# A change to a kernel

A Trainium2 kernel in raw Bass. Each change is traced through the code before it is run; then its result is given, and at the end why.

## The inputs

From the reference program:

~~~python
kernel_name = 'mk_adj_resnorm_d4_adj_256_a24c0c'
~~~

The reference program's inputs, by name, type and shape:

~~~text
x: float32 [4096, 256]
adj: int32 [4096, 4096]
L0_gnn_W: float32 [4, 256, 64]
L0_gnn_a: float32 [4, 128, 1]
L1_gnn_W: float32 [256, 256]
L1_gnn_a1: float32 [64]
L1_gnn_a2: float32 [64]
L2_gnn_W: float32 [256, 256]
L2_gnn_a_src: float32 [256, 1]
L2_gnn_a_dst: float32 [256, 1]
L2_gnn_W_bcdt: float32 [256, 384]
L2_gnn_b_bcdt: float32 [384]
L2_gnn_abp_w: float32 [128, 256]
L2_gnn_abp_b: float32 [256]
L2_gnn_cp_w: float32 [128, 1]
L2_gnn_cp_b: float32 [1]
L2_gnn_W_hz: float32 [256, 1024]
L2_gnn_b_hz: float32 [1024]
L2_gnn_out_w: float32 [512, 256]
L2_gnn_out_b: float32 [256]
L2_gnn_fe1_w: float32 [256, 512]
L2_gnn_fe1_b: float32 [512]
L2_gnn_fe_ln_g: float32 [512]
L2_gnn_fe_ln_b: float32 [512]
L2_gnn_fe2_w: float32 [512, 256]
L2_gnn_fe2_b: float32 [256]
L2_gnn_A: float32 [128]
L2_gnn_D: float32 [1]
L2_gnn_g1_w: float32 [512, 512]
L2_gnn_g1_b: float32 [512]
L2_gnn_g_ln_g: float32 [512]
L2_gnn_g_ln_b: float32 [512]
L2_gnn_g2_w: float32 [512, 256]
L2_gnn_g2_b: float32 [256]
L2_gnn_ln_g: float32 [256]
L2_gnn_ln_b: float32 [256]
L3_gnn_W: float32 [256, 256]
L3_gnn_b: float32 [256]
L3_gnn_a: float32 [256, 1]
~~~

## The kernel

This version passes the check below. Parts that the changes do not touch are left out, as marked.

~~~python
from contextlib import ExitStack
import concourse.bass as bass
from concourse import mybir
ds = bass.ds
ALU = mybir.AluOpType
ACT = mybir.ActivationFunctionType
AX = mybir.AxisListType
RMAX = bass.bass_isa.ReduceOp.max
F32 = mybir.dt.float32
BF16 = mybir.dt.bfloat16
FP8 = mybir.dt.float8e4
U8 = mybir.dt.uint8
U32 = mybir.dt.uint32
I32 = mybir.dt.int32
P = 128
N = 4096
F = 256
T = N // P
QT = 4
QUADS = T // QT
H = 4
D = F // H
C = D + 1
PARTS = 3
KW = PARTS * C
GT = 4
GI = GT * P
NG = N // GI
BITS = 8
Q = T // BITS
WORDS = GI // 4
ONE = 0x40404040
BIG = 2.0 ** 60
SLOPES = (0.01, 0.2, 0.2)
# ... lines 35 to 41 stand in the diff
DI = 512
SD = 128
ET = 2
EI = ET * P
# ... lines 46 to 53 stand in the diff
    def enter(self, i, per):
        self.base, self.per, self.local = self.start + i * per, per, 0
    def settle(self):
        self.start += self.local
        self.base, self.local = self.start, 0
# ... lines 59 to 62 left out
    def next(self):
        self.local += 1
        return self.base + self.local
def gnn_kernel(nc, A, out, last_layer=3):
    with ExitStack() as ctx:
        def sb(name, shape, dt=F32):
            return ctx.enter_context(nc.sbuf_tensor(name, shape, dt))
        def sem(name):
            return ctx.enter_context(nc.semaphore(name))
        packed = sb("packed", [P, Q, N // 4], U32)
# ... lines 73 to 78 left out
        edge = rings[:, 0:2 * Q * WORDS].rearrange("p (s q w) -> p s q w", s=2, q=Q)
        pos = ring[:, 0]
        neg = ring[:, 1]
        srow = sb("srow", [P, 2, GI])
        arena = sb("arena", [P, T * F])
        weights = sb("weights", [P, 2, F + 2 * H])
        avec = sb("avec", [P, 2, F])
        bvec = sb("bvec", [P, F])
        scores = sb("scores", [P, 2 * H, T])
        kscores = sb("kscores", [P, H, T])
        kpass = sb("kpass", [P, 2, T])
        emul = sb("emul", [P, 2, H, T])
        cmul = sb("cmul", [P, 2, H, T])
        zrow = sb("zrow", [P, 3, H, T])
        smax = sb("smax", [P, 2, H])
# ... lines 94 to 101 left out
        minus_half, minus_one = exponents[:, 0:1], exponents[:, 1:1 + GT].unsqueeze(2)
        credits = sb("credits", [P, 16])
        ident = sb("ident", [P, P])
# ... lines 105 to 116 stand in the diff
        xT = xT.rearrange("p (t k n) -> p t k n", t=QT, k=2)
        proom = vtmp_pool[:, :, :, :].rearrange("p a n c -> p (a n c)")
        class Room:
            def __init__(self, view):
                self.view, self.at = view, 0
            def take(self, *shape):
                n = 1
                for d in shape:
                    n *= d
                piece = self.view[:, self.at:self.at + n]
                self.at += n
                assert self.at <= self.view.shape[1]
                names = "abc"[:len(shape)]
# ... lines 130 to 142 stand in the diff
        row = {name: room.take(w) for name, w in row_widths.items()}
        hatt, hs2, henh, gate, fused = (room.take(ET, F) for _ in range(5))
        whs = room.take(ET, F)
        room = Room(rroom)
        whT, hsT, uT = room.take(2, EI), room.take(2, EI), room.take(4, EI)
        bcdt, baT = room.take(ET, 3 * SD), room.take(EI)
        room = Room(aroom)
        z_tanh, h_part = room.take(2, EI), room.take(2, EI)
        room = Room(sroom)
        z_part, dt_exp = room.take(2, EI), room.take(ET, SD)
        room = Room(proom)
        ba, c_prod, est, base = room.take(ET, SD), room.take(SD), room.take(3, ET, 16), room.take(ET, F)
        wide_g = Room(sums[:, :, :, :, :].rearrange("p a t k c -> p (a t k c)")).take(ET, DI)
# ... lines 156 to 161 stand in the diff
        attn_dram = nc.dram_tensor("attn_dram", [N, F], F32)[:, :]
        bank = [ctx.enter_context(nc.psum_tensor(f"bank{i}", [P, 512], F32)) for i in range(8)]
        src_dram = [nc.dram_tensor(f"src_dram{l}", [H * T, P], F32)[:, :] for l in range(3)]
# ... lines 165 to 169 left out
        s_packmm = sem("pack_matmul")
        s_packed = sem("packed_stored")
        s_const = sem("constants_made")
        s_dve = sem("dve_chain")
# ... lines 174 to 180 left out
        s_xtps = sem("xt_in_psum")
        s_xt = sem("xt_made")
        s_hps = sem("h_in_psum")
        s_h = sem("h_made")
# ... lines 185 to 189 left out
        s_pmax = sem("partition_max")
        s_max = sem("max_made")
        s_shift = sem("shifts_made")
        s_exps = sem("exps_made")
        s_emul = sem("layer3_weights_made")
        s_vfirst = sem("dve_values_made")
        s_vals = sem("values_made")
        s_srow = [sem("srow_loaded0"), sem("srow_loaded1")]
        s_above = sem("above_made")
        s_sides = sem("sides_made")
        s_unit = sem("unit_multiplied")
        s_sums = sem("sums_made")
# ... lines 202 to 210 stand in the diff
        E.baT_ps, E.baT, E.ab_ps, E.hsT = (sem(n) for n in ("e_baT_in_psum", "e_baT_made", "e_abT_in_psum",
                                                            "e_hsT_made"))
        E.hz_ps, E.z_tanh, E.uT = (sem(n) for n in ("e_hz_in_psum", "e_z_tanh", "e_uT_made"))
        E.out_ps, E.hs2, E.parts = sem("e_out_in_psum"), sem("e_hs2_made"), sem("e_parts_made")
# ... lines 215 to 218 left out
        E.wide_ps, E.var, E.rstd, E.norm = (sem(n) for n in ("e_wide_in_psum", "e_wide_var", "e_wide_rstd",
                                                             "e_wide_normed"))
        E.lin, E.tanh, E.silu = (sem(n) for n in ("e_wide_scaled", "e_wide_tanh", "e_wide_silu"))
        E.T_ps, E.T = sem("e_wideT_in_psum"), sem("e_wideT_made")
        E.fe2_ps, E.henh, E.g2_ps, E.gate_in, E.gate = (sem(n) for n in (
            "e_fe2_in_psum", "e_henh_made", "e_g2_in_psum", "e_gate_in", "e_gate_tanh"))
        E.fused, E.fvar, E.frstd, E.fnorm, E.x = (sem(n) for n in (
            "e_fused", "e_fused_var", "e_fused_rstd", "e_fused_normed", "e_x_made"))
        block = ctx.enter_context(nc.Block())
        SUMS = NG * H + 1
        @block.sync
        def _(sp):
# ... lines 231 to 259 left out
            def score_rows(l):
                sp.wait_ge(s_src, l + 1)
                sp.dma_start(src_dram[l], srcT[:, :]).then_inc(s_srcst, 16)
                sp.wait_ge(s_srcst, 16 * (l + 1))
                flat = src_dram[l].rearrange("a b -> (a b)")
                def load(slot, grp):
                    sp.dma_start(srow[:, slot, :], flat[ds(grp * GI, GI)].partition_broadcast(P))\
                        .then_inc(s_srow[slot], 16)
# ... lines 268 to 273 stand in the diff
                    load(1, 1)
                    with sp.Fori(0, PACKING // 2) as gg:
                        for slot in range(2):
                            for i in range(GT):
                                load_adj(gg * (2 * GT) + (PACKED_FIRST + slot * GT + i))
                            load_next(gg + 1, slot)
                    first = 1 + PACKING // 2
# ... lines 281 to 310 stand in the diff
                    sp.dma_start(r, src.partition_broadcast(P)).then_inc(E.rows, 16)
# ... lines 312 to 317 stand in the diff
                    sp.wait_ge(E.parts, g)
                    load_attention(g)
            sp.dma_start(x[:, :, :], A["x"].rearrange("(t p) f -> p t f", p=P)).then_inc(s_x, 16)
            load_weights(0)
            for half in range(2):
                sp.dma_start(adj_in[:, half, :], A["adj"][0:P, half * 2048:(half + 1) * 2048])\
                    .then_inc(s_adj[half], 16)
            with sp.Fori(1, PACKED_FIRST) as t:
# ... lines 326 to 337 stand in the diff
                sp.wait_ge(s_xmade, q * QT + (T * (last_layer + 1) + QT))
                sp.dma_start(out[ds(q * (QT * P), QT * P), :].rearrange("(t p) f -> p t f", p=P),
                             x[:, ds(q * QT, QT), :]).then_inc(s_out, 16)
            sp.wait_ge(s_out, 16 * QUADS)
        loaded_weights = [16 * 10, 16 * 19, 16 * 22, 16 * 25]
        def value_parts(eng, chain, vtmp, kind, j0, n, p, slot):
# ... lines 344 to 354 left out
            eng.tensor_tensor(rest, big, part[0], ALU.subtract).then_inc(chain.sem, 1)
# ... lines 356 to 360 left out
            return eng.tensor_tensor(part[2], rest, part[1], ALU.subtract)
        VALUE_LINKS = 4
        @block.gpsimd
# ... lines 364 to 371 stand in the diff
                               base=0, pattern=[[-1, P]], channel_multiplier=1).then_inc(s_pool, 1)
            pool.wait_ge(s_pool, chain.next())
# ... lines 374 to 392 left out
            def stage_x():
                pool.wait_ge(s_x, 16)
                with pool.Fori(0, QUADS) as q:
                    pool.wait_ge(s_xtps, q * 2 + 1)
# ... lines 397 to 403 stand in the diff
                if l < 3:
                    pool.wait_ge(s_exps, l + 1)
                else:
                    pool.wait_ge(s_emul, 1)
                with pool.Fori(0, POOL_CHUNKS[l]) as c:
                    chain.enter(c, VALUE_LINKS)
# ... lines 410 to 419 stand in the diff
                    pool.tensor_tensor(quot[:, 0], sums[:, par, :, 0, :], c[0], ALU.mult)
                    pool.tensor_tensor(quot[:, 1], sums[:, par, :, 1, :], c[1], ALU.mult)\
# ... lines 422 to 424 left out
                    pool.tensor_tensor(quot[:, 2], quot[:, 0], quot[:, 1], ALU.add).then_inc(s_pool, 1)
# ... lines 426 to 444 left out
                done.then_inc(s_quot, 1)
            def attention(l):
                kinds = 2 if l < 3 else 1
                per_group = VALUE_LINKS * kinds + (3 if l < 3 else 2)
# ... lines 449 to 455 stand in the diff
                            chain.enter(g, links)
                            if p < H - 1:
                                for kind in range(kinds):
                                    made = value_parts(pool, chain, vtmp_pool, kind, g * GT, GT, p + 1, 1 - p % 2)
                                made.then_inc(s_vals, 1)
                            quotient(l, p, g, par)
                    chain.leave(NG)
                if l < 3:
                    return
                quotient(3, H - 1, 0, 0)
                quotient(3, H - 1, 1, 1)
                make_rstd(4, 0)
                chain.settle()
                with pool.Fori(1, NG // 2) as gg:
                    chain.enter(gg - 1, 2 * (2 + 1))
                    for par in range(2):
                        quotient(3, H - 1, gg * 2 + par, par)
                        make_rstd(4, gg * 2 + (par - 1))
                chain.leave(NG // 2 - 1)
                make_rstd(4, QUADS - 1)
                chain.settle()
            def rstd(stats, waits, at, signal):
                pool.wait_ge(waits, at)
                pool.nop(nofuse=True)
                pool.tensor_scalar(stats[:, 8:9], stats[:, 7:8], EPS, None, ALU.add).then_inc(s_pool, 1)
                pool.wait_ge(s_pool, chain.next())
# ... lines 482 to 488 stand in the diff
                        pool.wait_ge(E.norm, at + (t + 1))
                        pool.tensor_tensor(tiles[:, t, :], tiles[:, t, :], row[gain], ALU.mult).then_inc(s_pool, 1)
                        pool.wait_ge(s_pool, chain.next())
                        pool.tensor_tensor(tiles[:, t, :], tiles[:, t, :], row[shift], ALU.add).then_inc(E.lin, 1)
# ... lines 493 to 534 left out
            for l in range(last_layer + 1):
                if l == 3:
                    dense2()
                if l > 0:
                    rstd_of_quads(l)
# ... lines 540 to 547 stand in the diff
                rstd_of_quads(last_layer + 1)
        @block.scalar
        def _(act):
            def dense(l, q):
                for half in range(2):
                    act.wait_ge(s_xtps, q * 2 + (l * 2 * QUADS + half + 2))
                    act.activation(xT[:, 2 * half:2 * half + 2].rearrange("p t k n -> p (t k n)"), bank[half][:, :],
                                   ACT.Copy).then_inc(s_xt, 1)
# ... lines 556 to 571 left out
            def elu_exp(q):
                act.wait_ge(s_elumin, q + 1)
                act.activation(ex, low, ACT.Exp).then_inc(s_eluexp, 1)
            def stats(l):
                if l < 3:
                    act.wait_ge(s_srcps, l + 1)
# ... lines 578 to 584 stand in the diff
                else:
                    act.activation(emul[:, 0, 0, :], emul[:, 0, 0, :], ACT.Exp).then_inc(s_exps, 1)
            def attention(l):
                with act.Fori(0, H // 2) as pp:
                    for slot in range(2):
                        p = pp * 2 + slot
                        act.activation(kpass[:, slot:slot + 1, :], kscores[:, ds(p, 1), :], ACT.Copy)\
                            .then_inc(s_kpass, 1)
                        act.wait_ge(s_kpass, p + (l * H + 1))
                        act.nop(nofuse=True)
                        with act.Fori(0, NG // 2) as gg:
                            for par in range(2):
                                act.wait_ge(s_srow[par], (p * (NG // 2) + gg + (l * H * NG // 2 + 1)) * 16)
                                act.nop(nofuse=True)
                                for k in range(BITS):
                                    act.wait_ge(s_sides, (p * NG + gg * 2) * BITS
                                                + (l * H * UNITS + par * BITS + k - 1 + CREDIT))
                                    act.nop(nofuse=True)
                                    for q in range(Q):
                                        last = act.activation(
# ... lines 605 to 610 stand in the diff
                    for t in range(ET):
                        act.wait_ge(E.T_ps, at + (t + 1))
                        act.activation(wideT[:, t].rearrange("p k n -> p (k n)"), bank[(7, 5)[t]][:, :],
                                       ACT.Copy, scale=scale).then_inc(E.T, 1)
                def tanhs(at, out_tiles, tiles):
                    for t in range(ET):
                        act.wait_ge(E.lin, at + (t + 1))
                        act.activation(out_tiles[t], tiles[:, t, :], ACT.Tanh, scale=0.5).then_inc(E.tanh, 1)
# ... lines 619 to 666 left out
            for l in range(last_layer + 1):
# ... lines 668 to 680 left out
                    tanh_rows(QUADS - 1)
                else:
# ... lines 683 to 690 stand in the diff
                with act.Fori(0, QUADS) as q:
                    elu_exp(q)
        @block.tensor
        def _(pe):
            def dense(l, q):
                for half in range(2):
                    for i in (2 * half, 2 * half + 1):
                        pe.wait_ge(s_xmade, q * QT + (l * T + i + 1))
# ... lines 699 to 710 left out
            def pack(t):
                for half in range(2):
# ... lines 713 to 721 left out
                    last.then_inc(s_packmm, 1)
            def src_rows(l):
                pe.wait_ge(s_h, T * (l + 1) + 1)
                pe.transpose(bank[4][:, 0:P], scores[:, 0:H, :].rearrange("p h t -> p (h t)"), ident[:, :])\
# ... lines 726 to 732 stand in the diff
                        first, final = (k == 0 and q == 0), (k == BITS - 1 and q == Q - 1)
                        for it in range(GT):
                            acc = bank[GT * par + it]
                            rows = slice(it * P, (it + 1) * P)
# ... lines 737 to 744 left out
                    last.then_inc(s_unit, 1)
                    if packing is not None and k % 2 == 0:
                        pack(packing + k // 2)
            def one_pass(l, slot, p):
                pe.wait_ge(s_vals, p * NG + (values_before(l) + POOL_CHUNKS[l]))
# ... lines 750 to 760 stand in the diff
                            one_pass(l, slot, pp * 2 + slot)
                    return
                pe.wait_ge(s_vals, POOL_CHUNKS[0])
                for begin, end in ((0, PACKING), (PACKING, NG)):
                    with pe.Fori(begin, end) as g:
                        pe.wait_ge(s_sums, g + 2)
                        pe.nop(nofuse=True)
                        group(0, 0, 0, g, g * GT + PACKED_FIRST if begin == 0 else None)
# ... lines 769 to 774 stand in the diff
                    for k in range(len(lhsT)):
                        last = pe.matmul(dst, lhsT[k], rhs[k], start=(k == 0), stop=(k == len(lhsT) - 1))
                    return last
                def rows(m, t):
# ... lines 779 to 790 left out
                def step(i, new, old):
# ... lines 792 to 851 left out
                    if new:
# ... lines 853 to 859 left out
                        for t in range(ET):
                            pe.wait_ge(E.T, T_count(i, 2) + (t + 1))
# ... lines 862 to 864 left out
                with pe.Fori(1, EG) as i:
                    step(i, True, True)
# ... lines 867 to 873 stand in the diff
                    dense2()
                pe.wait_ge(s_wfix, l + 1)
                with pe.Fori(0, QUADS) as q:
                    dense(l, q)
                    if l == 0:
# ... lines 879 to 885 stand in the diff
        def _(dve):
            chain = Chain(s_dve)
            def fold_weights(l):
                dve.wait_ge(s_w, loaded_weights[l])
                for k in range(2):
                    for s in range(2):
                        if l < 3:
                            product = prod[:, s, :]
                            dve.tensor_tensor(product, weights[:, k, 0:F], avec[:, s, :], ALU.mult).then_inc(s_dve, 1)
                            dve.wait_ge(s_dve, chain.next())
                            col = F + s * H
                            if l < 2:
                                dve.tensor_reduce(weights[:, k, col:col + H],
                                                  product.rearrange("p (h d) -> p h d", h=H), AX.X, ALU.add)\
# ... lines 900 to 909 stand in the diff
                for half in range(2):
                    dve.wait_ge(s_adj[half], (t + 1) * 16)
                    dve.wait_ge(s_packmm, t * 2 + (half + 1))
                    dve.tensor_scalar(adj_bf[:, half, :], adj_in[:, half, :], 0, None, ALU.is_gt)\
                        .then_inc(s_adjbf, 1)
            def store_packed(t):
                for half in range(2):
                    dve.wait_ge(s_packmm, t * 2 + (half + 1 + CREDIT))
# ... lines 918 to 992 left out
            def tanh_in(q):
                dve.wait_ge(s_h, q * QT + (3 * T + 1 + QT))
                dve.tensor_tensor(low, h[:, ds(q * QT, QT), :], bvec[:, :].unsqueeze(1).to_broadcast([P, QT, F]),
                                  ALU.add).then_inc(s_tanhin, 1)
            def tanh_scores(q):
                dve.wait_ge(s_tanh, q + 1)
                dve.tensor_tensor(low, ex, avec[:, 0:1, :].to_broadcast([P, QT, F]), ALU.mult).then_inc(s_dve, 1)
                dve.wait_ge(s_dve, chain.next())
                dve.tensor_reduce(scores[:, H, ds(q * QT, QT)], low, AX.X, ALU.add).then_inc(s_dve, 1)
                dve.wait_ge(s_dve, chain.next())
            def rest_of_first_values(l):
                with dve.Fori(POOL_CHUNKS[l], FIRST_CHUNKS) as c:
# ... lines 1005 to 1011 stand in the diff
                    dve.wait_ge(s_h, T * (l + 1) + 1)
                src, dst = scores[:, 0:H, :], scores[:, H:H + n, :]
                dve.tensor_reduce(smax[:, 0, 0:n], dst, AX.X, ALU.max).then_inc(s_pmax, 1)
                dve.wait_ge(s_max, l + 1)
                top = smax[:, 1, 0:n].unsqueeze(2).to_broadcast([P, n, T])
                shifted = dve.tensor_tensor(emul[:, 0, 0:n, :], dst, top, ALU.subtract)
                if l == 3:
                    shifted.then_inc(s_shift, 1)
                    dve.tensor_scalar(zrow[:, 0, 0, :], scores[:, 0, :], 0.0, None, ALU.not_equal).then_inc(s_dve, 1)
# ... lines 1021 to 1040 left out
                dve.tensor_scalar(kscores[:, :, :], dst, BIG, None, ALU.mult).then_inc(s_shift, 1)
                chain.settle()
                dve.wait_ge(s_exps, l + 1)
                with dve.Fori(0, FIRST_CHUNKS) as c:
                    chain.enter(c, VALUE_LINKS + 1)
                    value_parts(dve, chain, vtmp_dve, 1, c * CHUNK, CHUNK, 0, 0).then_inc(s_dve, 1)
                    dve.wait_ge(s_dve, chain.next())
                chain.leave(FIRST_CHUNKS)
# ... lines 1049 to 1065 stand in the diff
                    dve.nop(nofuse=True)
                    for i in range(QT):
                        last = dve.bn_stats(lnst[:, i, 0:6], x[:, ds(q * QT + i, 1), :].squeeze(1))
# ... lines 1069 to 1081 left out
            def group(l, g, gg, par, banks_before, packing=None, norm=None):
                if norm is None:
                    chain.enter(g, LINKS[l])
# ... lines 1085 to 1091 stand in the diff
                    if l == 3:
                        dve.wait_ge(s_unit, unit - 1 + CREDIT)
                        dve.tensor_scalar(edge[:, r], words, shift[0], ONE, shift[1], ALU.bitwise_and)\
                            .then_inc(s_sides, 1)
                    else:
# ... lines 1097 to 1099 left out
                        dve.wait_ge(s_above, unit + 1)
# ... lines 1101 to 1117 left out
            def attention(l):
                if l == 0:
                    for begin, end in ((0, PACKING // 2), (PACKING // 2, NG // 2)):
                        with dve.Fori(begin, end) as gg:
                            for par in range(2):
                                group(0, gg * 2 + par, gg, par, 0,
                                      gg * (2 * GT) + (PACKED_FIRST + par * GT) if begin == 0 else None)
                    evacuate(0, 0, 1, NG)
                    group(0, NG, 0, 0, None)
                    group(0, NG + 1, 0, 1, 0)
                    one_pass(0, 1, 1)
                    with dve.Fori(2, H) as p:
                        one_pass(0, p)
                elif l < 3:
                    with dve.Fori(0, H) as p:
                        one_pass(l, p)
                else:
                    with dve.Fori(0, H - 1) as p:
                        one_pass(l, p)
                    last_pass = (H - 1) * NG
                    for par in range(2):
                        group(3, last_pass + par, 0, par, 1 - par)
                    with dve.Fori(1, NG // 2) as gg:
                        for par in range(2):
                            group(3, gg * 2 + (last_pass + par), gg, par, 1 - par, norm=gg * 2 + (par - 2))
                    chain.leave(NG - 2)
                    evacuate(3, 1, 1, H * NG)
                    for q in (QUADS - 2, QUADS - 1):
                        for k in range(BITS):
                            output_norm(q, k)
                    chain.settle()
                    return
                if LINKS[l]:
# ... lines 1151 to 1156 stand in the diff
                dve.wait_ge(s_dve, chain.next())
                dve.tensor_scalar(ecol[:, 24:25], c_cp, 1.0, None, ALU.add).then_inc(s_dve, 1)
                dve.wait_ge(s_dve, chain.next())
                dve.tensor_scalar(c_d_twice, c_d, 2.0, None, ALU.mult)
                dve.tensor_scalar(c_hz_half, c_hz[:, 4:8], 0.5, None, ALU.mult).then_inc(E.ready, 1)
# ... lines 1162 to 1164 left out
                def stats(tile, st, signal):
                    n = tile.shape[-1]
                    dve.bn_stats(st[:, 0:6], tile).then_inc(s_dve, 1)
                    dve.wait_ge(s_dve, chain.next())
                    dve.nop(nofuse=True)
                    dve.bn_aggr(st[:, 6:8], st[:, 0:6]).then_inc(signal, 1)
# ... lines 1171 to 1286 left out
            dve.memset(credits[:, 2:3], 0.0).then_inc(s_sums, 1)
            for l in range(last_layer + 1):
                if l == 3:
                    dense2()
                fold_weights(l)
                if l == 0:
# ... lines 1293 to 1305 stand in the diff
    import numpy as _np
# ... lines 1307 to 1320 left out
~~~

## The check

Each version is built for the chip and then run in the instruction-level simulator with its race detector on. The run must end, and the outputs must be finite and agree with the reference within bounds. A version can fail by a data race, a semaphore race, a deadlock, NaN or inf, wrong values, a read of memory that it has not written, or a refusal by the build. The simulator fills memory that was never written with NaN and refuses most reads of bytes that still belong to an earlier tile. The race detector takes semaphore waits and drains, with what follows from them, as order. Queue order serves between TensorE's matmuls and transposes, except in the row-tile case below; on another engine it does not order a compute instruction's write after an earlier compute instruction's read, whatever the distance. It also counts as data races, when nothing orders them, two engines on one PSUM bank and 32-partition quadrant, reads included; two matmuls from different row tiles of one tiling mode into one bank and quadrant; and two Pool instructions in which different Q7 cores both read or both write the same 16 partitions, the cores being counted from each operand's start partition. A wait on an engine's compute instruction covers its earlier compute instructions. Most reads of SBUF or PSUM bytes last written under another tensor's name are refused, padding included.

## Change 1, to the kernel above

~~~diff
--- before.py
+++ after.py
@@ -35,7 +35,7 @@
 EPS = 1e-5
 CHUNK = 8
 FIRST_CHUNKS = T // CHUNK
-POOL_CHUNKS = {0: 3, 1: 3, 2: 3, 3: 1}
+POOL_CHUNKS = {0: 3, 1: 3, 3: 1}
 UNITS = NG * BITS
 PACKED_FIRST = QUADS
 PACKING = (T - PACKED_FIRST) // GT
@@ -46,8 +46,15 @@
 EG = T // ET
 CREDIT = 2
 NORM_LINKS = {1: 4, 2: 2, 3: 1, 4: 2}
+TURN = {0: 0, 1: 1, 3: 2}
 def values_before(l):
-    return sum(POOL_CHUNKS[m] + (H - 1) * NG for m in range(l))
+    return sum(POOL_CHUNKS[m] + (H - 1) * NG for m in TURN if m < l)
+def first_values_until(l):
+    return sum(FIRST_CHUNKS - POOL_CHUNKS[m] for m in TURN if m <= l)
+B2 = 1.0 - SLOPES[2]
+UP, DOWN = 2.0 ** 80, 2.0 ** -80
+ROW_CAP, COL_CAP = 90.0, 70.0
+VW = F + 1
 class Chain:
     def __init__(self, sem):
         self.sem, self.start, self.local, self.base = sem, 0, 0, 0
@@ -105,12 +112,14 @@
         powers = sb("powers", [P, BITS, P], BF16)
         adj_in = arena[:, 0:4096].bitcast(I32).rearrange("p (s n) -> p s n", s=2)
         adj_bf = arena[:, 4096:6144].bitcast(BF16).rearrange("p (s n) -> p s n", s=2)
-        attn2 = arena[:, :].rearrange("p (t f) -> p t f", f=F)
         packed_bytes = packed[:, :, :].bitcast(U8)
         vroom = values[:, :, :, :].rearrange("p s t c -> p (s t c)").bitcast(F32)
         rroom = rings[:, :].bitcast(F32)
         aroom = above[:, :, :, :].rearrange("p s q n -> p (s q n)").bitcast(F32)
         sroom = srow[:, :, :].rearrange("p s n -> p (s n)")
+        attn_out = rroom[:, CHUNK * 2 * C:CHUNK * 2 * C + 2 * GT * F].rearrange("p (o t f) -> p o t f", o=2, t=GT)
+        v2 = vroom[:, 0:T * VW].rearrange("p (q k c) -> p q k c", q=Q, k=BITS)
+        w2 = vroom[:, T * VW:T * VW + 2 * Q * GI].rearrange("p (r q n) -> p r q n", r=2, q=Q)
         tiles_room = vroom[:, T * KW:]
         low, ex, xs, xT = (tiles_room[:, i * QT * F:(i + 1) * QT * F] for i in range(4))
         low, ex, xs = (m.rearrange("p (t f) -> p t f", t=QT) for m in (low, ex, xs))
@@ -130,13 +139,14 @@
                 if len(shape) == 1:
                     return piece
                 return piece.rearrange(f"p ({' '.join(names)}) -> p {' '.join(names)}", **dict(zip(names, shape)))
-        room = Room(vroom)
+        room = Room(arena[:, :])
         m_fe1, m_fe2 = room.take(2, DI), room.take(4, F)
         m_bcdt, m_abp = room.take(2, 3 * SD), room.take(F)
         m_hz, m_out = room.take(2, 2 * DI), room.take(4, F)
-        m_g1, m_g2 = room.take(4, DI), room.take(4, F)
+        m_g1 = room.take(4, DI)
+        room = Room(vroom)
+        m_g2 = room.take(4, F)
         wide, wide_tanh, wideT = room.take(ET, DI), room.take(ET, DI), room.take(ET, 4, P)
-        room = Room(arena[:, :])
         row_widths = {"b_bcdt": 3 * SD, "cp_w": SD, "out_b": F, "fe1_b": DI, "fe_ln_g": DI, "fe_ln_b": DI,
                       "fe2_b": F, "g1_b": DI, "g_ln_g": DI, "g_ln_b": DI, "g2_b": F, "ln_g": F, "ln_b": F,
                       "A": SD}
@@ -156,6 +166,8 @@
         wide_g_tanh = [powers[:, :, :].bitcast(F32).rearrange("p k n -> p (k n)")[:, 0:DI],
                        quot[:, :, :, :].rearrange("p a t c -> p (a t c)")[:, 0:DI]]
         ecol = sb("ecol", [P, 32])
+        inv2 = sb("inv2", [P, 2, GT])
+        f2, q2 = cmul[:, 0, 0, :], cmul[:, 1, 0, :]
         c_abp, c_hz, c_hz_half = ecol[:, 0:2], ecol[:, 2:10], ecol[:, 10:14]
         c_d, c_cp, top_dt, sum_dt, inv_dt, one_c = (ecol[:, i:i + 1] for i in (14, 15, 16, 18, 20, 22))
         c_d_twice = ecol[:, 28:29]
@@ -202,9 +214,16 @@
         s_quot = sem("quotients_made")
         s_out = sem("out_stored")
         s_kpass = sem("pass_scores_made")
+        s2_row = sem("l2_row_shifted")
+        s2_rowexp = sem("l2_row_exp")
+        s2_w = sem("l2_weights_made")
+        s2_unit = sem("l2_unit_multiplied")
+        s2_inv = sem("l2_sums_inverted")
+        s2_out = sem("l2_quotients_made")
+        s2_stored = [sem("l2_rows_stored0"), sem("l2_rows_stored1")]
         class E:
             pass
-        E.weights, E.rows, E.stored = sem("e_weights_loaded"), sem("e_rows_loaded"), sem("e_attention_stored")
+        E.weights, E.rows = sem("e_weights_loaded"), sem("e_rows_loaded")
         E.hatt, E.whs, E.ready = sem("e_attention_loaded"), sem("e_wh_staged"), sem("e_constants_ready")
         E.whT_ps, E.whT = sem("e_whT_in_psum"), sem("e_whT_made")
         E.bc_ps, E.top, E.exp, E.ba = (sem(n) for n in ("e_bcdt_in_psum", "e_dt_max", "e_dt_exp", "e_ba_made"))
@@ -268,6 +287,10 @@
                 def load_next(gg, slot):
                     sp.wait_ge(s_above, (gg * 2 + (l * H * NG + slot - 1)) * BITS)
                     load(slot, gg * 2 + slot)
+                if l == 2:
+                    load(0, 0)
+                    load(1, 1)
+                    return load
                 first = 0
                 if l == 0:
                     load(0, 0)
@@ -281,30 +304,28 @@
                 with sp.Fori(first, H * NG // 2) as gg:
                     for slot in range(2):
                         load_next(gg, slot)
-            def dense2():
-                def store(begin, end):
-                    sp.dma_start(attn_dram[:, begin:end].rearrange("(t p) f -> p t f", p=P),
-                                 attn2[:, :, begin:end]).then_inc(E.stored, 16)
+            def dense2(load_row):
                 def load(*matrices):
                     for name, m in matrices:
                         sp.dma_start(m, A[f"L2_gnn_{name}"].rearrange("(k p) f -> p k f", p=P))\
                             .then_inc(E.weights, 16)
-                sp.wait_ge(s_quot, 3 * H * NG - NG + CREDIT)
-                store(0, F - D)
-                sp.wait_ge(s_vals, values_before(3))
-                sp.wait_ge(s_unit, (3 * H - 1) * UNITS + CREDIT)
-                load(("W_bcdt", m_bcdt), ("fe1_w", m_fe1), ("W_hz", m_hz), ("fe2_w", m_fe2), ("out_w", m_out))
-                sp.wait_ge(s_quot, 3 * H * NG + CREDIT)
-                store(F - D, F)
-                sp.wait_ge(s_unit, 3 * H * UNITS + CREDIT)
-                load(("g1_w", m_g1), ("g2_w", m_g2))
+                load(("W_bcdt", m_bcdt), ("fe1_w", m_fe1), ("W_hz", m_hz), ("fe2_w", m_fe2), ("out_w", m_out),
+                     ("g1_w", m_g1))
                 sp.dma_start(m_abp, A["L2_gnn_abp_w"]).then_inc(E.weights, 16)
+                for g in range(NG):
+                    if g + 2 < NG:
+                        sp.wait_ge(s2_w, (g + 1) * BITS)
+                        load_row(g % 2, g + 2)
+                    sp.wait_ge(s2_out, g + 1 + CREDIT)
+                    sp.dma_start(attn_dram[g * GI:(g + 1) * GI, :].rearrange("(t p) f -> p t f", p=P),
+                                 attn_out[:, g % 2]).then_inc(s2_stored[g % 2], 16)
+                sp.wait_ge(s2_unit, UNITS + CREDIT)
+                load(("g2_w", m_g2))
                 for name, c in (("abp_b", c_abp), ("b_hz", c_hz)):
                     sp.dma_start(c, A[f"L2_gnn_{name}"].rearrange("(c p) -> p c", p=P),
                                  allow_slow_non_contiguous=True).then_inc(E.rows, 16)
                 for name, c in (("D", c_d), ("cp_b", c_cp)):
                     sp.dma_start(c, A[f"L2_gnn_{name}"].partition_broadcast(P)).then_inc(E.rows, 16)
-                sp.wait_ge(E.stored, 32)
                 for name, r in row.items():
                     src = A[f"L2_gnn_{name}"]
                     src = src[:, 0] if name == "cp_w" else src
@@ -312,6 +333,8 @@
                 def load_attention(g):
                     sp.dma_start(hatt, attn_dram[ds(g * EI, EI), :].rearrange("(t p) f -> p t f", p=P))\
                         .then_inc(E.hatt, 16)
+                for stored in s2_stored:
+                    sp.wait_ge(stored, 16 * (NG // 2))
                 load_attention(0)
                 with sp.Fori(1, EG) as g:
                     sp.wait_ge(E.T_ps, g * (3 * ET) - 2 * ET + ET)
@@ -326,12 +349,12 @@
                 load_adj(t)
             for l in range(4):
                 if l < 3:
-                    score_rows(l)
+                    load_row = score_rows(l)
                 if l < min(3, last_layer):
                     sp.wait_ge(s_h, T * (l + 1) + 1)
                     load_weights(l + 1)
                 if l == 2:
-                    dense2()
+                    dense2(load_row)
                 if l == last_layer:
                     break
             with sp.Fori(0, QUADS) as q:
@@ -364,8 +387,8 @@
         def _(pool):
             chain = Chain(s_pool)
             pool.memset(exponents[:, 1:1 + GT], -1.0)
-            for i, signal in enumerate((s_quot, s_quot)):
-                pool.memset(credits[:, i:i + 1], 0.0).then_inc(signal, 1)
+            for i, signal in enumerate((s_quot, s_quot, s2_out, s2_out)):
+                pool.memset(credits[:, 12 + i:13 + i], 0.0).then_inc(signal, 1)
             pool.memset(ident[:, :], 0.0).then_inc(s_pool, 1)
             pool.wait_ge(s_pool, chain.next())
             pool.affine_select(out=ident[:, :], in_=ident[:, :], compare_op=ALU.not_equal, fill=1.0,
@@ -397,7 +420,7 @@
                     pool.nop(nofuse=True)
                     pool.tensor_copy(xs, x[:, ds(q * QT, QT), :]).then_inc(s_xmade, QT)
             def global_max(l):
-                n = H if l < 3 else 1
+                n = H if l < 2 else 1
                 pool.wait_ge(s_pmax, l + 1)
                 pool.partition_all_reduce(smax[:, 1, 0:n], smax[:, 0, 0:n], P, RMAX).then_inc(s_max, 1)
             def first_values(l):
@@ -410,10 +433,9 @@
                     value_parts(pool, chain, vtmp_pool, 0, c * CHUNK, CHUNK, 0, 0).then_inc(s_vals, 1)
                 chain.leave(POOL_CHUNKS[l])
             def quotient(l, p, g, par):
-                target = attn2 if l == 2 else h
-                pool.wait_ge(s_sums, p * NG + g + (l * SUMS + 3))
+                pool.wait_ge(s_sums, p * NG + g + (TURN[l] * SUMS + 3))
                 pool.nop(nofuse=True)
-                dst = target[:, ds(g * GT, GT), ds(p * D, D)]
+                dst = h[:, ds(g * GT, GT), ds(p * D, D)]
                 if l < 3:
                     c = [cmul[:, s, ds(p, 1), ds(g * GT, GT)].rearrange("p a n -> p n a")
                          .to_broadcast([P, GT, C]) for s in range(2)]
@@ -449,7 +471,7 @@
                 for p in range(H if l < 3 else H - 1):
                     links = per_group - (0 if p < H - 1 else VALUE_LINKS * kinds)
                     if p < H - 1:
-                        pool.wait_ge(s_unit, p * UNITS + (CREDIT + l * H * UNITS))
+                        pool.wait_ge(s_unit, p * UNITS + (CREDIT + TURN[l] * H * UNITS))
                     with pool.Fori(0, NG // 2) as gg:
                         for par in range(2):
                             g = gg * 2 + par
@@ -482,7 +504,6 @@
                 pool.nop(nofuse=True)
                 pool.tensor_tensor(stats[:, 9:10], stats[:, 8:9], minus_half, ALU.pow).then_inc(signal, 1)
             def dense2():
-                pool.wait_ge(E.stored, 32)
                 pool.wait_ge(E.rows, 16 * (4 + len(row)))
                 def scale_wide(at, tiles, gain, shift):
                     for t in range(ET):
@@ -540,8 +561,9 @@
                 else:
                     stage_x()
                 global_max(l)
-                first_values(l)
-                attention(l)
+                if l != 2:
+                    first_values(l)
+                    attention(l)
             if last_layer == 2:
                 dense2()
             if last_layer < 3:
@@ -578,7 +600,10 @@
                     act.activation(srcT[:, :], bank[4][:, 0:P], ACT.Copy).then_inc(s_src, 1)
                 act.wait_ge(s_shift, l + 1)
                 e, c = (m[:, :, :, :].rearrange("p k h t -> p k (h t)") for m in (emul, cmul))
-                if l < 3:
+                if l == 2:
+                    act.activation(emul[:, 1, 0, :], emul[:, 1, 0, :], ACT.Exp)
+                    act.activation(emul[:, 0, 0, :], emul[:, 0, 0, :], ACT.Exp, scale=0.5).then_inc(s_exps, 1)
+                elif l < 3:
                     act.activation(e[:, 1], e[:, 0], ACT.Exp, scale=SLOPES[l])
                     act.activation(e[:, 0], e[:, 0], ACT.Exp)
                     act.activation(c, c, ACT.Exp).then_inc(s_exps, 1)
@@ -605,6 +630,22 @@
                                             above[:, k % 2, q, :], srow[:, par, :], ACT.Relu, scale=BIG,
                                             bias=kpass[:, slot, q * BITS + k:q * BITS + k + 1], saturate=False)
                                     last.then_inc(s_above, 1)
+            def row_exp(g):
+                act.wait_ge(s2_row, g + 1)
+                act.activation(srow[:, g % 2, :], srow[:, g % 2, :], ACT.Exp, scale=B2 / 2).then_inc(s2_rowexp, 1)
+            def attention2():
+                row_exp(0)
+                for g in range(NG):
+                    if g + 1 < NG:
+                        row_exp(g + 1)
+                    if g >= 2:
+                        act.wait_ge(s2_stored[g % 2], 16 * (g // 2))
+                    act.wait_ge(s2_inv, g + 1)
+                    act.nop(nofuse=True)
+                    for it in range(GT):
+                        last = act.activation(attn_out[:, g % 2, it, :], bank[GT * (g % 2) + it][:, 0:F], ACT.Copy,
+                                              scale=inv2[:, g % 2, it:it + 1])
+                    last.then_inc(s2_out, 1)
             def dense2():
                 act.wait_ge(E.ready, 1)
                 def copy_T(at, scale):
@@ -683,8 +724,10 @@
                     with act.Fori(0, QUADS) as q:
                         dense(l, q)
                 stats(l)
-                if l < 3:
+                if l < 2:
                     attention(l)
+                elif l == 2:
+                    attention2()
             if last_layer == 2:
                 dense2()
             if last_layer == 0:
@@ -726,7 +769,7 @@
                     .then_inc(s_srcps, 1)
             def group(l, slot, par, at, packing=None):
                 for k in range(BITS):
-                    pe.wait_ge(s_sides, at * BITS + (l * H * UNITS + k + 1 + CREDIT))
+                    pe.wait_ge(s_sides, at * BITS + (TURN[l] * H * UNITS + k + 1 + CREDIT))
                     pe.nop(nofuse=True)
                     for q in range(Q):
                         v = values[:, slot, q * BITS + k, :]
@@ -750,11 +793,11 @@
                 pe.nop(nofuse=True)
                 with pe.Fori(0, NG // 2) as gg:
                     for par in range(2):
-                        pe.wait_ge(s_sums, p * NG + gg * 2 + (l * SUMS + par + 1))
+                        pe.wait_ge(s_sums, p * NG + gg * 2 + (TURN[l] * SUMS + par + 1))
                         pe.nop(nofuse=True)
                         group(l, slot, par, p * NG + gg * 2 + par)
             def attention(l):
-                pe.wait_ge(s_vfirst, sum(FIRST_CHUNKS - POOL_CHUNKS[m] for m in range(l + 1)))
+                pe.wait_ge(s_vfirst, first_values_until(l))
                 if l > 0:
                     with pe.Fori(0, H // 2) as pp:
                         for slot in range(2):
@@ -769,6 +812,20 @@
                 pe.wait_ge(s_sums, NG + 2)
                 for p in range(1, H):
                     one_pass(0, p % 2, p)
+            def attention2():
+                with pe.Fori(0, NG // 2) as gg:
+                    for par in range(2):
+                        pe.wait_ge(s2_out, gg * 2 + (par - 1 + CREDIT))
+                        pe.nop(nofuse=True)
+                        for k in range(BITS):
+                            pe.wait_ge(s2_w, gg * (2 * BITS) + (par * BITS + k + 1))
+                            pe.nop(nofuse=True)
+                            for q in range(Q):
+                                for it in range(GT):
+                                    last = pe.matmul(bank[GT * par + it][:, 0:VW],
+                                                     w2[:, k % 2, q, it * P:(it + 1) * P], v2[:, q, k, :],
+                                                     start=(k == 0 and q == 0), stop=(k == BITS - 1 and q == Q - 1))
+                            last.then_inc(s2_unit, 1)
             def dense2():
                 pe.wait_ge(E.weights, 16 * 8)
                 def product(dst, lhsT, rhs):
@@ -867,7 +924,7 @@
                 step(EG, False, True)
             pe.wait_ge(s_const, 2)
             pe.wait_ge(s_x, 16)
-            for i, signal in enumerate((s_unit, s_unit, s_packmm, s_packmm, s_xtps)):
+            for i, signal in enumerate((s_unit, s_unit, s_packmm, s_packmm, s_xtps, s2_unit, s2_unit)):
                 pe.transpose(bank[i][:, 0:P], ident[:, :], ident[:, :]).then_inc(signal, 1)
             for l in range(last_layer + 1):
                 if l == 3:
@@ -879,7 +936,10 @@
                         pack(q)
                 if l < 3:
                     src_rows(l)
-                attention(l)
+                if l == 2:
+                    attention2()
+                else:
+                    attention(l)
             if last_layer == 2:
                 dense2()
         @block.vector
@@ -900,10 +960,9 @@
                                     .then_inc(s_dve, 1)
                                 dve.wait_ge(s_dve, chain.next())
                             else:
-                                for hd in range(H):
-                                    dve.tensor_reduce(weights[:, k, col + hd:col + hd + 1], product,
-                                                      AX.X, ALU.add).then_inc(s_dve, 1)
-                                    dve.wait_ge(s_dve, chain.next())
+                                dve.tensor_reduce(weights[:, k, col:col + 1], product,
+                                                  AX.X, ALU.add).then_inc(s_dve, 1)
+                                dve.wait_ge(s_dve, chain.next())
                 chain.settle()
                 dve.memset(credits[:, 8 + l:9 + l], 0.0).then_inc(s_wfix, 1)
             def convert(t):
@@ -1005,7 +1064,73 @@
                     chain.enter(c - POOL_CHUNKS[l], VALUE_LINKS)
                     value_parts(dve, chain, vtmp_dve, 0, c * CHUNK, CHUNK, 0, 0).then_inc(s_vfirst, 1)
                 chain.leave(FIRST_CHUNKS - POOL_CHUNKS[l])
-                dve.wait_ge(s_vfirst, sum(FIRST_CHUNKS - POOL_CHUNKS[m] for m in range(l + 1)))
+                dve.wait_ge(s_vfirst, first_values_until(l))
+            def stats2():
+                dve.wait_ge(s_h, T * 3 + 1)
+                dve.tensor_reduce(smax[:, 0, 0:1], scores[:, H:H + 1, :], AX.X, ALU.max).then_inc(s_pmax, 1)
+                dve.wait_ge(s_max, 3)
+                dve.nop(nofuse=True)
+                dve.tensor_scalar(emul[:, 0, 0, :], scores[:, H, :], smax[:, 1, 0:1], None, ALU.subtract)\
+                    .then_inc(s_dve, 1)
+                dve.wait_ge(s_dve, chain.next())
+                dve.tensor_scalar(emul[:, 1, 0, :], emul[:, 0, 0, :], -B2 / 2, COL_CAP, ALU.mult, ALU.min)\
+                    .then_inc(s_shift, 1)
+                shift_row(0, 0)
+                dve.wait_ge(s_exps, 3)
+                dve.nop(nofuse=True)
+                dve.scalar_tensor_tensor(out=q2, in0=emul[:, 1, 0, :], scalar=DOWN, in1=emul[:, 1, 0, :],
+                                         op0=ALU.mult, op1=ALU.mult)
+                dve.scalar_tensor_tensor(out=f2, in0=emul[:, 0, 0, :], scalar=UP, in1=emul[:, 0, 0, :],
+                                         op0=ALU.mult, op1=ALU.mult).then_inc(s_dve, 1)
+                dve.wait_ge(s_dve, chain.next())
+                dve.tensor_copy(v2[:, :, :, F:VW], f2.rearrange("p (q k) -> p q k", q=Q).unsqueeze(3))
+                square_row(0, 0)
+            def shift_row(g, par):
+                dve.wait_ge(s_srow[par], (g // 2 + (H * NG + 1)) * 16)
+                dve.nop(nofuse=True)
+                dve.tensor_scalar(srow[:, par, :], srow[:, par, :], smax[:, 1, 0:1], ROW_CAP, ALU.add, ALU.min)\
+                    .then_inc(s2_row, 1)
+            def square_row(g, par):
+                dve.wait_ge(s2_rowexp, g + 1)
+                dve.nop(nofuse=True)
+                dve.scalar_tensor_tensor(out=srow[:, par, :], in0=srow[:, par, :], scalar=DOWN, in1=srow[:, par, :],
+                                         op0=ALU.mult, op1=ALU.mult).then_inc(s_dve, 1)
+                dve.wait_ge(s_dve, chain.next())
+            def invert2(g, par):
+                dve.wait_ge(s2_unit, (g + 1) * BITS + CREDIT)
+                for it in range(GT):
+                    last = dve.reciprocal(inv2[:, par, it:it + 1], bank[GT * par + it][:, F:VW])
+                last.then_inc(s2_inv, 1)
+            def attention2():
+                for g in range(NG):
+                    par = g % 2
+                    for k in range(BITS):
+                        unit = g * BITS + k
+                        r = k % 2
+                        shift = (6 - k, ALU.logical_shift_left) if k <= 6 else (1, ALU.logical_shift_right)
+                        if g == 0:
+                            f = f2.rearrange("p (q k) -> p q k", q=Q)[:, :, k:k + 1].to_broadcast([P, Q, F])
+                            dve.tensor_tensor(v2[:, :, k, 0:F], h[:, :, :].rearrange("p (q k) f -> p q k f", q=Q)[:, :, k, :],
+                                              f, ALU.mult)
+                        dve.tensor_scalar(edge[:, r], packed[:, :, g * WORDS:(g + 1) * WORDS], shift[0], ONE, shift[1],
+                                          ALU.bitwise_and).then_inc(s_dve, 1)
+                        dve.wait_ge(s_dve, chain.next())
+                        dve.wait_ge(s2_unit, unit - 1 + CREDIT)
+                        dve.nop(nofuse=True)
+                        for q in range(Q):
+                            last = dve.scalar_tensor_tensor(out=w2[:, r, q, :], in0=srow[:, par, :],
+                                                            scalar=q2[:, q * BITS + k:q * BITS + k + 1],
+                                                            in1=edge[:, r, q, :].bitcast(FP8),
+                                                            op0=ALU.max, op1=ALU.mult)
+                        last.then_inc(s2_w, 1)
+                        if k == 1 and g > 0:
+                            invert2(g - 1, 1 - par)
+                        if k == 3 and g + 1 < NG:
+                            shift_row(g + 1, 1 - par)
+                        if k == 5 and g + 1 < NG:
+                            square_row(g + 1, 1 - par)
+                invert2(NG - 1, 1)
+                chain.settle()
             def stats(l):
                 n = H if l < 3 else 1
                 if l < 3:
@@ -1049,17 +1174,17 @@
                 rest_of_first_values(l)
             def evacuate(l, half, slot, count):
                 kinds = 2 if l < 3 else 1
-                dve.wait_ge(s_unit, count * BITS + (l * H * UNITS + CREDIT))
-                dve.wait_ge(s_quot, count + (l * H * NG + CREDIT - 1))
+                dve.wait_ge(s_unit, count * BITS + (TURN[l] * H * UNITS + CREDIT))
+                dve.wait_ge(s_quot, count + (TURN[l] * H * NG + CREDIT - 1))
                 for it in range(GT):
                     parts = bank[GT * half + it][:, 0:kinds * KW].rearrange("p (k a c) -> p k c a", k=kinds, a=PARTS)
                     last = dve.tensor_reduce(sums[:, slot, it, 0:kinds, :], parts, AX.X, ALU.add)
                 last.then_inc(s_sums, 1)
-            LINKS = {0: 2 * BITS, 1: 2 * BITS, 2: 2 * BITS, 3: 0}
+            LINKS = {0: 2 * BITS, 1: 2 * BITS, 3: 0}
             def output_norm(q, k):
                 xq, hq = (m[:, ds(q * QT, QT), :] for m in (x, h))
                 if k == 2:
-                    dve.wait_ge(s_quot, q + (4 * H * NG - NG + 1 + CREDIT))
+                    dve.wait_ge(s_quot, q + (3 * H * NG - NG + 1 + CREDIT))
                     dve.tensor_tensor(xq, xq, hq, ALU.add).then_inc(s_dve, 1)
                 elif k == 3:
                     dve.wait_ge(s_dve, chain.next())
@@ -1085,7 +1210,7 @@
                 else:
                     chain.enter(norm, 2)
                 for k in range(BITS):
-                    unit = g * BITS + (l * H * UNITS + k)
+                    unit = g * BITS + (TURN[l] * H * UNITS + k)
                     r = k % 2
                     shift = (6 - k, ALU.logical_shift_left) if k <= 6 else (1, ALU.logical_shift_right)
                     words = packed[:, :, ds(gg * (2 * WORDS) + par * WORDS, WORDS)]
@@ -1151,6 +1276,8 @@
                     chain.leave(H * NG)
                 evacuate(l, 1, 1, H * NG)
             def dense2():
+                for stored in s2_stored:
+                    dve.wait_ge(stored, 16 * (NG // 2))
                 dve.wait_ge(E.rows, 16 * (4 + len(row)))
                 dve.tensor_tensor(row["b_bcdt"][:, 2 * SD:], row["b_bcdt"][:, 2 * SD:], row["A"], ALU.add)\
                     .then_inc(s_dve, 1)
@@ -1293,13 +1420,18 @@
                     with dve.Fori(0, QUADS) as t:
                         pack(t)
                 else:
-                    dve.wait_ge(s_quot, l * H * NG + CREDIT)
+                    if l < 3:
+                        dve.wait_ge(s_quot, l * H * NG + CREDIT)
                     between(l)
-                stats(l)
-                attention(l)
+                if l == 2:
+                    stats2()
+                    attention2()
+                else:
+                    stats(l)
+                    attention(l)
             if last_layer == 2:
                 dense2()
-            if last_layer < 3:
+            if last_layer < 2:
                 dve.wait_ge(s_quot, (last_layer + 1) * H * NG + CREDIT)
                 between(last_layer + 1)
 def kernel(**inputs):
~~~

### Trace

1. Inventory, in diff order.
 - Tables: `POOL_CHUNKS` loses layer 2. `TURN`, `first_values_until`, exponent scales and caps, and `VW`=257 arrive.
 - Views: `attn2` goes. `attn_out` lies in `rings`, and `v2` and `w2` in `values`. Matrices move to `arena`, rows and tiles to `values`. `inv2`, `f2` and `q2` are new.
 - Semaphores: `s2_*` added, `E.stored` removed.
 - SP: two initial row loads, a static store loop, new wait placement.
 - Pool: credits at columns 12 to 15, one maximum in layer 2, no values or quotients there, one dense2 wait removed.
 - ACT: half-exponent exps, row exps, scaled copies out of PSUM.
 - PE: fp32 group matmuls and two extra credit transposes.
 - DVE: one score column folded, `stats2`, `attention2`, `TURN` offsets, new dense2 waits.

2. Do the views fit? The two slots of `values` follow from `tiles_room` starting at T*KW = 6240 floats, so 12480 floats if the slots are equal. `v2` takes 32*257 = 8224 and `w2` 2*4*512 = 4096, ending at 12320. The arena matrices are 1024+1024+768+256+2048+1024+2048 = 8192, exactly T*F. The new vroom chain is `m_g2` 1024, wides 3072, rows 4992, five tiles 2560, `whs` 512: 12160. `attn_out` spans 1040 to 3088 in `rroom`; the rings declaration is left out, though `edge` ends at 1024, below it.

3. Row scores. `fold_weights(2)` writes only `col` for each s. The other score columns keep finite old values, so the transpose of `scores[:, 0:H]` reads nothing unwritten. Head 0 occupies the first T rows of `src_dram[2]`, so `flat[grp*512...]` covers 0 to 4095. Slots got 16 loads in each of layers 0 and 1; the next brings `s_srow` to 33*16, matching `(g // 2 + (H * NG + 1)) * 16` at g=0. At g=7 it asks 36*16, the fourth load of slot 1.

4. Is `srow` overwritten early? The load for g+2 waits `s2_w >= (g+1)*BITS`, signalled after DVE's last multiply of group g, and that multiply follows the exp and the squaring. The first loads follow `s_src >= 3`, an ACT instruction after all of ACT's layer 1 reads. The slot is free at both times.

5. `stats2`. `emul[:,0,0]` is written and waited, then `emul[:,1,0]` raises `s_shift` to 3. ACT exponentiates both and raises `s_exps` to 3. DVE makes `q2`, then `f2` with `s_dve`, and waits; that wait covers `q2` too. `smax[:,1]` is waited through `s_max >= 3`. Old `cmul` readers are covered by `s_quot >= 2*H*NG + CREDIT`.

6. The arithmetic. The weight exp(max(z, 0.2z)) divided by exp(0.2 s) is exp(d)*max(exp(0.8s), exp(-0.8d)). With the top shifted, row and `q2` carry DOWN, and `f2` carries UP. The q cap gives e^140*2^-80, near 2^122, finite; `(x*DOWN)*x` keeps the intermediate small. The row cap gives about 2^24. The edge byte 0x40 is a common factor in numerator and column 256, so it cancels. Bits k=0..6 shift left by 6-k and k=7 shifts right by 1. Values agree at ordinary score sizes.

7. Edge slot reuse: `edge[:, r]` is written before the `s2_unit` wait. Does unit 2's write race with unit 0's reads on DVE? Unit 1's edge write was issued after unit 0's multiplies and was waited through `chain.next()`, and that wait covers earlier DVE instructions. For `w2`, unit 0 asks `s2_unit` 1, unit 1 asks 2, unit 2 asks 3 (unit 0 multiplied), and unit 63 asks 64, which is unit 61. Slot parity holds.

8. `v2`. The column copy and the `v2[:, :, k, 0:F]` writes of g=0 precede the `s2_w` of their unit, and PE waits gg*16+par*8+k+1. `v2` overlies low/ex and `w2` overlies xs/xT; the stated `s_h >= 97` comes after the dense transposes and products that consumed xs/xT.

9. PSUM, groups 0, 1, 2, 7. PE waits `s2_out` of g+1: 1 and 2 are credits, 3 means group 0 copied, 8 means groups 0 to 5 copied. DVE inverts g-1 at k=1 after `s2_unit >= g*8+2`, while PE is on the other four banks. ACT reads after `s2_inv >= g+1`, so never beside the reciprocal. The outputs have 257 fp32, under the 512 that the Trainium skill's PSUM page allows one bank. Each group starts afresh with `start` in its own bank.

10. `inv2` reuse at g=2: `s2_unit >= 26` needs PE group 2, which needed `s2_out >= 3`, so ACT's reads of group 0 ended. For `attn_out` at g=2, ACT waits `s2_stored[0] >= 16`; at g=7 it waits `s2_stored[1] >= 48`.

11. Cycle check. ACT runs row_exp(1), then quotient 0, which needs DVE g=1 k=1. DVE reaches that after squaring row 1 at g=0 k=5, which row_exp(1) allows. row_exp(2) needs DVE g=1 k=3 and the load released by `s2_w >= 8`. SP then waits `s2_out >= 3` before the store, independent of row 2. In the middle, g=4: SP loads row 5 after `s2_w >= 32` and the store of group 2, both past. At g=7 nothing is loaded or shifted, and the closing invert waits `s2_unit >= 66`. No cycle.

12. The offsets. TURN[3]=2: PE sides, DVE units and `evacuate`, pool `s_unit`, `s_sums` and `s_quot` all drop one layer. `output_norm` uses 3*H*NG. `s_vals` for layer 3 starts at `values_before(3)`, two layers, and the waits on `s_vfirst` are for 1+1+3 = 5. ACT's `s_sides` and SP's `s_above` keep l because only layers 0 and 1 use them. The printed users agree.

13. Dense2 entry. `E.weights` gets 5+1+1+1 = 8 loads. DVE waits both `s2_stored` for 64 before `E.ready`, and ACT waits `E.ready`, so `rroom` is not overwritten beneath a store. `load_attention(0)` follows the same waits. `m_g2` and the rows load after `s2_unit >= 66`. Pool loses `E.stored`: if pool stages `whs`, PE might write a bank that ACT still copies in group 7. The lines that stage `whs` are left out, so this stays open.

14. Leaving dense2: xT at 9312 to 10336 now lies over `hatt`, `hs2` and part of `henh`. PE waits `s_wfix >= 4`, raised by DVE after its dense2, so DVE's reads are over. The xs span overlies `ln_g` and `ln_b`; whether layer 3 writes xs while pool uses them is in left-out lines.

15. Operands: `scalar_tensor_tensor` takes fp32, a [P,1] fp32 scalar and an fp8 input, all in SBUF. Reciprocal reads one PSUM input. ACT Copy with a per-partition scale fits `func(scale*in+bias)`. Pool touches no PSUM. Credits 12 to 15 do not meet 2 or 8 to 11.

16. Weighing: no printed line yields a fault. The riskiest new access is PE's reuse of a bank two groups later, closed by `pe.wait_ge(s2_out, gg * 2 + (par - 1 + CREDIT))`. The remaining doubt is a possible race at dense2's entry or exit in unprinted code. The forecast is a pass.

Verdict before the run: it passes the check (chance of passing: 69 in 100).

### Result

The version passed the check. It also gave the right result on a Trainium2 chip.

## Why change 1 passed

A near version failed with a semaphore race:

~~~text
SemaphoreRace: Activation (I-4617) waits for semaphore $148 l2_rows_stored >= 96, which can be met by SP (I-404) (incremented it to 96) and also by SP (I-406) (incremented it to 112): on hardware the wait may pass after either.
~~~

From that version to this one:

~~~diff
--- before.py
+++ after.py
@@ -221,5 +221,5 @@
         s2_inv = sem("l2_sums_inverted")
         s2_out = sem("l2_quotients_made")
-        s2_stored = sem("l2_rows_stored")
+        s2_stored = [sem("l2_rows_stored0"), sem("l2_rows_stored1")]
         class E:
             pass
@@ -319,5 +319,5 @@
                     sp.wait_ge(s2_out, g + 1 + CREDIT)
                     sp.dma_start(attn_dram[g * GI:(g + 1) * GI, :].rearrange("(t p) f -> p t f", p=P),
-                                 attn_out[:, g % 2]).then_inc(s2_stored, 16)
+                                 attn_out[:, g % 2]).then_inc(s2_stored[g % 2], 16)
                 sp.wait_ge(s2_unit, UNITS + CREDIT)
                 load(("g2_w", m_g2))
@@ -334,5 +334,6 @@
                     sp.dma_start(hatt, attn_dram[ds(g * EI, EI), :].rearrange("(t p) f -> p t f", p=P))\
                         .then_inc(E.hatt, 16)
-                sp.wait_ge(s2_stored, 16 * NG)
+                for stored in s2_stored:
+                    sp.wait_ge(stored, 16 * (NG // 2))
                 load_attention(0)
                 with sp.Fori(1, EG) as g:
@@ -639,5 +640,5 @@
                         row_exp(g + 1)
                     if g >= 2:
-                        act.wait_ge(s2_stored, 16 * (g - 1))
+                        act.wait_ge(s2_stored[g % 2], 16 * (g // 2))
                     act.wait_ge(s2_inv, g + 1)
                     act.nop(nofuse=True)
@@ -1276,5 +1277,6 @@
                 evacuate(l, 1, 1, H * NG)
             def dense2():
-                dve.wait_ge(s2_stored, 16 * NG)
+                for stored in s2_stored:
+                    dve.wait_ge(stored, 16 * (NG // 2))
                 dve.wait_ge(E.rows, 16 * (4 + len(row)))
                 dve.tensor_tensor(row["b_bcdt"][:, 2 * SD:], row["b_bcdt"][:, 2 * SD:], row["A"], ALU.add)\
~~~

The easiest place to break is ACT's reuse of an `attn_out` slot. Group g's copy overwrites the rows that the store of group g-2 reads, while the store of group g-1 may still be in flight. SP issues store g after `sp.wait_ge(s2_out, g + 1 + CREDIT)`, so when ACT reaches group 7, stores 5 and 6 can both be outstanding.

The near version counted all stores on one semaphore and waited `16 * (g - 1)`, which is 96 at g=7. That is the value in the message: the wait for `l2_rows_stored >= 96` can be met by the increment to 96 and also by the one to 112. The message does not name the groups; by the count they are likely stores 5 and 6. The deciding rule is in the message, and the Trainium skill's DMA page gives the reason: engines finish independently, so two DMAs in flight on one semaphore can fill each other's count.

Here the store increments `s2_stored[g % 2]` and ACT waits `s2_stored[g % 2] >= 16 * (g // 2)`. At g=7 that is 48, from stores 1, 3 and 5. Store 7 needs `s2_out` at 10, hence ACT's own group 7 copy, which follows the wait. Each slot therefore never has two stores in flight, and full counts mean landed data.

The trace in hindsight. The forecast was right. Step 10 comes nearest: it gives `s2_stored[0] >= 16` at g=2 and `s2_stored[1] >= 48` at g=7, both right on recount. It never asks whether another store could meet those waits, the risk that the near version shows; step 16 instead names PSUM bank reuse as riskiest.

Step 13 leaves the staging of `whs` open and step 14 the writing of xs, both on left-out lines. The pass settles them only for the simulator's checks; on the chip the result was right. Step 2 guesses equal slots of `values`, and step 3 the finite old score columns.

To carry over. When DMA stores from alternating buffer slots signal completion, check whether a later store can already be in flight at each wait without being ordered after the increments that the wait counts; if it can, give each slot its own semaphore and confirm that the slot's next store depends on the wait or on those increments.
